# Start-up order of the input and parameter loads with the matmul engine's initial waits, and the slot of the dispatch exponential on the activation engine

A Trainium2 kernel in raw Bass, reviewed for correctness before it was run.

## The reference

~~~python
import numpy as np
import jax
import jax.numpy as jnp
def _softmax(x, axis=-1):
    return jax.nn.softmax(x, axis=axis)
def _gelu(x):
    return jax.nn.gelu(x, approximate=True)
def _silu(x):
    return jax.nn.silu(x)
def _sigmoid(x):
    return jax.nn.sigmoid(x)
def _layernorm(x, axis=-1, eps=1e-05):
    m = jnp.mean(x, axis=axis, keepdims=True)
    v = jnp.var(x, axis=axis, keepdims=True)
    return (x - m) / jnp.sqrt(v + eps)
def _scatter_add(tgt, idx, src, axis=0):
    return tgt.at[idx].add(src)
def _segment_sum(src, seg, n):
    return jax.ops.segment_sum(src, seg, n)
kernel_name = 'mk_early_fusion_d1_tok_img768_r4_543e65'
def setup_inputs(seed: int=0):
    np.random.seed(seed)
    _w = jnp.asarray
    def _rec_inputs():
        import jax
        import jax.numpy as jnp
        _rk = jax.random.key(seed)
        x = 7.57192e-06 + 1.00007 * jax.random.normal(jax.random.fold_in(_rk, 1), (32, 3, 224, 224), jnp.float32)
        txt = 0.00277252 + 1.14258 * jax.random.normal(jax.random.fold_in(_rk, 2), (32, 77, 192), jnp.float32)
        return (x, txt)
    x, txt = _rec_inputs()
    def _L0_tok_setup():
        import jax, jax.numpy as jnp
        import numpy as np
        from jax import lax
        P = 16
        S = 8
        key = jax.random.key(seed)
        k1, k2, k3, k4, k5 = jax.random.split(key, 5)
        B, C, H, W = (64, 3, 224, 224)
        D = 192
        patch_dim = C * P * P
        out = (H - P) // S + 1
        n_tok = out * out + 1
        return {'x': jax.random.normal(k1, (B, C, H, W), dtype=jnp.float32), 'w': jax.random.normal(k2, (D, patch_dim), dtype=jnp.float32) * 0.02, 'b': jax.random.normal(k3, (D,), dtype=jnp.float32) * 0.02, 'cls_token': jax.random.normal(k4, (1, 1, D), dtype=jnp.float32), 'pos_embedding': jax.random.normal(k5, (1, n_tok, D), dtype=jnp.float32)}
    _L0_tok_all = _L0_tok_setup()
    _L0_tok_in = {k: v for k, v in _L0_tok_all.items() if k in ('w', 'b', 'cls_token', 'pos_embedding')}
    del _L0_tok_all
    def _L0_attn_setup():
        import jax, jax.numpy as jnp
        import numpy as np
        import math
        DIM = 192
        NUM_HEADS = 12
        def _xavier_uniform(key, out_f, in_f):
            a = math.sqrt(6.0 / (in_f + out_f))
            return jax.random.uniform(key, (out_f, in_f), jnp.float32, -a, a)
        key = jax.random.key(seed)
        k_x, k_qw, k_qB, k_pw, k_pB = jax.random.split(key, 5)
        B, N = (16, 256)
        x = jax.random.normal(k_x, (B, N, DIM), jnp.float32)
        qkv_w = _xavier_uniform(k_qw, 3 * DIM, DIM)
        qkv_b = jnp.zeros((3 * DIM,), jnp.float32)
        qkv_B = jax.random.normal(k_qB, (3 * DIM, DIM), jnp.float32) * math.sqrt(1.0 / DIM)
        proj_w = _xavier_uniform(k_pw, DIM, DIM)
        proj_b = jnp.zeros((DIM,), jnp.float32)
        proj_B = jax.random.normal(k_pB, (DIM, DIM), jnp.float32) * math.sqrt(1.0 / DIM)
        return {'x': x, 'qkv_w': qkv_w, 'qkv_b': qkv_b, 'qkv_B': qkv_B, 'proj_w': proj_w, 'proj_b': proj_b, 'proj_B': proj_B}
    _L0_attn_all = _L0_attn_setup()
    _L0_attn_in = {k: v for k, v in _L0_attn_all.items() if k in ('qkv_w', 'qkv_b', 'qkv_B', 'proj_w', 'proj_b', 'proj_B')}
    del _L0_attn_all
    def _L0_ffn_setup():
        import jax, jax.numpy as jnp
        import numpy as np
        EPS = 1e-06
        def l2_normalize(x, axis):
            norm = jnp.sqrt(jnp.square(x).sum(axis=axis, keepdims=True))
            return x * (1.0 / (norm + EPS))
        key = jax.random.key(seed)
        ks = jax.random.split(key, 8)
        b, m, d = (32, 256, 192)
        n, p = (8, 4)
        h = d // 8
        X = jax.random.normal(ks[0], (b, m, d), dtype=jnp.float32)
        std_slot = float(np.sqrt(2.0 / (d + n * p)))
        slot_params = jax.random.normal(ks[1], (d, n, p), dtype=jnp.float32) * std_slot
        scale = jnp.ones((), dtype=jnp.float32)
        W_down = jax.random.normal(ks[2], (n, d, h), dtype=jnp.float32) * float(np.sqrt(1.0 / d))
        b_down = jnp.zeros((n, h), dtype=jnp.float32)
        W_up = jax.random.normal(ks[3], (n, h, d), dtype=jnp.float32) * float(np.sqrt(1.0 / h))
        b_up = jnp.zeros((n, d), dtype=jnp.float32)
        return {'X': X, 'slot_params': slot_params, 'scale': scale, 'W_down': W_down, 'b_down': b_down, 'W_up': W_up, 'b_up': b_up}
    _L0_ffn_all = _L0_ffn_setup()
    _L0_ffn_in = {k: v for k, v in _L0_ffn_all.items() if k in ('slot_params', 'scale', 'W_down', 'b_down', 'W_up', 'b_up')}
    del _L0_ffn_all
    return {'x': x, 'txt': txt, 'L0_tok_w': _L0_tok_in['w'], 'L0_tok_b': _L0_tok_in['b'], 'L0_tok_cls_token': _L0_tok_in['cls_token'], 'L0_tok_pos_embedding': _L0_tok_in['pos_embedding'], 'L0_attn_qkv_w': _L0_attn_in['qkv_w'], 'L0_attn_qkv_b': _L0_attn_in['qkv_b'], 'L0_attn_qkv_B': _L0_attn_in['qkv_B'], 'L0_attn_proj_w': _L0_attn_in['proj_w'], 'L0_attn_proj_b': _L0_attn_in['proj_b'], 'L0_attn_proj_B': _L0_attn_in['proj_B'], 'L0_ffn_slot_params': _L0_ffn_in['slot_params'], 'L0_ffn_scale': _L0_ffn_in['scale'], 'L0_ffn_W_down': _L0_ffn_in['W_down'], 'L0_ffn_b_down': _L0_ffn_in['b_down'], 'L0_ffn_W_up': _L0_ffn_in['W_up'], 'L0_ffn_b_up': _L0_ffn_in['b_up']}
def reference(x, txt, L0_tok_w, L0_tok_b, L0_tok_cls_token, L0_tok_pos_embedding, L0_attn_qkv_w, L0_attn_qkv_b, L0_attn_qkv_B, L0_attn_proj_w, L0_attn_proj_b, L0_attn_proj_B, L0_ffn_slot_params, L0_ffn_scale, L0_ffn_W_down, L0_ffn_b_down, L0_ffn_W_up, L0_ffn_b_up):
    import jax
    import jax.numpy as jnp
    def _L0_tok_ref(x, w, b, cls_token, pos_embedding):
        import jax, jax.numpy as jnp
        import numpy as np
        from jax import lax
        P = 16
        S = 8
        B = x.shape[0]
        patches = lax.conv_general_dilated_patches(x, filter_shape=(P, P), window_strides=(S, S), padding='VALID', dimension_numbers=('NCHW', 'OIHW', 'NCHW'))
        pd = patches.shape[1]
        patches = patches.reshape(B, pd, -1).transpose(0, 2, 1)
        tok = jnp.einsum('bnp,dp->bnd', patches, w) + b
        cls = jnp.broadcast_to(cls_token, (B, 1, tok.shape[-1]))
        out = jnp.concatenate([cls, tok], axis=1) + pos_embedding
        return out
    def _L0_attn_ref(x, qkv_w, qkv_b, qkv_B, proj_w, proj_b, proj_B):
        import jax, jax.numpy as jnp
        import numpy as np
        import math
        DIM = 192
        NUM_HEADS = 12
        def _xavier_uniform(key, out_f, in_f):
            a = math.sqrt(6.0 / (in_f + out_f))
            return jax.random.uniform(key, (out_f, in_f), jnp.float32, -a, a)
        B, N, C = x.shape
        hd = C // NUM_HEADS
        scale = hd ** (-0.5)
        qkv = x @ qkv_w.T + qkv_b
        qkv = qkv.reshape(B, N, 3, NUM_HEADS, hd).transpose(2, 0, 3, 1, 4)
        q, k, v = (qkv[0], qkv[1], qkv[2])
        attn = jnp.einsum('bhnd,bhmd->bhnm', q, k) * scale
        attn = jax.nn.softmax(attn, axis=-1)
        out = jnp.einsum('bhnm,bhmd->bhnd', attn, v)
        out = out.transpose(0, 2, 1, 3).reshape(B, N, C)
        return out @ proj_w.T + proj_b
    def _L0_ffn_ref(X, slot_params, scale, W_down, b_down, W_up, b_up):
        import jax, jax.numpy as jnp
        import numpy as np
        EPS = 1e-06
        def l2_normalize(x, axis):
            norm = jnp.sqrt(jnp.square(x).sum(axis=axis, keepdims=True))
            return x * (1.0 / (norm + EPS))
        b, m, d = X.shape
        _, n, p = slot_params.shape
        Xn = l2_normalize(X, axis=-1)
        sp = l2_normalize(slot_params, axis=1) * scale
        logits = jnp.einsum('bmd,dnp->bmnp', Xn, sp)
        D = jax.nn.softmax(logits, axis=1)
        C = jax.nn.softmax(logits.reshape(b, m, n * p), axis=2).reshape(b, m, n, p)
        X_tilde = jnp.einsum('bmd,bmnp->bnpd', Xn, D)
        H = jax.nn.gelu(jnp.einsum('bnpd,ndh->bnph', X_tilde, W_down) + b_down[None, :, None, :], approximate=False)
        Y_tilde = jnp.einsum('bnph,nhd->bnpd', H, W_up) + b_up[None, :, None, :]
        Y = jnp.einsum('bnpd,bmnp->bmd', Y_tilde, C)
        return Y
    h = _L0_tok_ref(x, L0_tok_w, L0_tok_b, L0_tok_cls_token, L0_tok_pos_embedding)
    h = jnp.concatenate([h, txt], axis=1)
    h = h + _L0_attn_ref(_layernorm(h, axis=-1), L0_attn_qkv_w, L0_attn_qkv_b, L0_attn_qkv_B, L0_attn_proj_w, L0_attn_proj_b, L0_attn_proj_B)
    h = h + _L0_ffn_ref(_layernorm(h, axis=-1), L0_ffn_slot_params, L0_ffn_scale, L0_ffn_W_down, L0_ffn_b_down, L0_ffn_W_up, L0_ffn_b_up)
    return h
_drawn_inputs = setup_inputs
def setup_inputs(seed=0):
    import zlib
    import numpy as np
    out = dict(_drawn_inputs(seed))
    spreads = {'L0_attn_qkv_b': (0.0, 0.1),
     'L0_attn_proj_b': (0.0, 0.1),
     'L0_ffn_b_down': (0.0, 0.478),
     'L0_ffn_b_up': (0.0, 0.1)}
    factors = {'L0_tok_b': 2.96, 'L0_ffn_slot_params': 8.0, 'L0_ffn_W_down': 8.0, 'L0_ffn_W_up': 3.389}
    for name, (base, spread) in spreads.items():
        noise = np.random.default_rng([zlib.crc32(name.encode()), seed]).standard_normal(out[name].shape)
        drawn = base * np.exp(spread * noise) if base else spread * noise
        out[name] = jnp.asarray(drawn.astype(out[name].dtype))
    for name, factor in factors.items():
        out[name] = (out[name] * factor).astype(out[name].dtype)
    return out
~~~

## The kernel before

This version passed the check below.

Parts that the change does not touch are left out, as marked.

~~~python
from contextlib import ExitStack
import concourse.bass as bass
from concourse import mybir
ALU = mybir.AluOpType
ACT = mybir.ActivationFunctionType
AX = mybir.AxisListType
F32 = mybir.dt.float32
BF16 = mybir.dt.bfloat16
C, IMG, P, S, D = 3, 224, 16, 8, 192
G = (IMG - P) // S + 1
BG = IMG // S
TXT = 77
NH, HD = 12, 16
NEXP, SLOTS, HID = 8, 4, 24
NS = NEXP * SLOTS
N = G * G + 1 + TXT
NT = 7
GR = 4
TG = GR * G
TGL = G * G - (NT - 1) * TG
TX = 7
TS = TG + TX
TL = N - (NT - 1) * TS
NP = N + 1
HF = NP // 2
KB = 6
KR = KB * HD
KS = KR + 2
NG = NH // 4
UNITS = NG * NT
TILES = UNITS * 4
Q_PARTS = (0, 0, 1, 1, 0, 2)
K_PARTS = (0, 1, 0, 1, 2, 0)
LN_EPS, L2_EPS = 1e-5, 1e-6
LIMIT = 36.0
ERF_NUM = (0.00022905065861350646, 0.0034082910107109506, 0.050955695062380861, 0.18520832239976145,
           1.128379143519084)
ERF_DEN = (-1.1791602954361697e-7, 0.000023547966471313185, 0.0010179625278914885, 0.014070470171167667,
           0.11098505178285362, 0.49746925110067538, 1.0)
ERF_MAX = 3.7439211627767994
PER = dict(
    x_loaded=48, txt_loaded=32, a_filled=22, a_drained=22, stats_done=7, a_chain=1, bound_chain=4, flag_ready=1, flag_seen=3, ln1_pool=2, xn_ready=1,
    hi_ready=6, r_ready=6, mid_ready=3, parts_ready=3, parts_written_0=16, parts_written_1=16, parts_written_2=16,
    group_loaded_0=192, group_loaded_1=192, group_loaded_2=192, m_loaded=384, shift_written=16,
    shift_loaded_0=16, shift_loaded_1=16, shift_loaded_2=16, s_filled=84, exp_done=84, pv_done=42, o_copied=6, o_bcast=6, o_guess=6, o_chain=7, o_ready=3,
    m_filled=86, m_drained=84, m_chain=2, shift_ready=1,
    c_filled=23, c_drained=23, c_chain=23, stats2_done=4, ln2_chain=5, ln2_pool=3, x2_ready=1, disp_exp=1, combine_ready=1, comb_exp=1, diag_ready=1,
    hidden_ready=1, out_written=80,
)
START = dict(c_drained=1, out_written=1)
def early_fusion(nc, B, t, scr_parts, scr_shift, out):
    with ExitStack() as ctx:
        def sb(name, shape, dt=F32):
            return ctx.enter_context(nc.sbuf_tensor(name, shape, dt))
        sem = {name: ctx.enter_context(nc.semaphore(name)) for name in PER}
        params_loaded = ctx.enter_context(nc.semaphore("params_loaded"))
        cls_placed = ctx.enter_context(nc.semaphore("cls_placed"))
        setup_dve = ctx.enter_context(nc.semaphore("setup_dve"))
        setup_pool = ctx.enter_context(nc.semaphore("setup_pool"))
        setup_done = ctx.enter_context(nc.semaphore("setup_done"))
        w_conv = sb("w_conv_sb", [128, 6, D])
        w_qk = sb("w_qk_sb", [96, 2, 2 * D])
        b_qk = sb("b_qk_sb", [128, 3])
        w_v = sb("w_v_sb", [97, 2, D])
        w_p = sb("w_p_sb", [128, 2, D])
        minus_first = sb("minus_first_sb", [128, 1])
        minus_last = sb("minus_last_sb", [128, 1])
        pos = sb("pos_sb", [TG, NT, D])
        slots = sb("slots_sb", [96, 2, NS])
        w_down = sb("w_down_sb", [96, 2, D])
        b_down = sb("b_down_sb", [96, 2])
# ... lines 72 to 81 left out
        held = sb("held", [1, 8])
        xa = sb("xa_sb", [128, 2, BG * G])
        xb = sb("xb_sb", [128, BG * G])
        h = sb("h", [TL, 2, NT, D])
        xn = sb("xn", [TL, NT, D])
# ... lines 87 to 116 left out
        sc2 = sb("sc2", [TL, 2, 8])
        lT = sb("lT", [NS, NP])
        nmax = sb("nmax", [NS, 1])
        dsum = sb("dsum", [NS, 1])
# ... lines 121 to 137 left out
        ps_s = ctx.enter_context(nc.psum_tensor("ps_s", [128, 2, 2, 512], F32))
        ps_o = ctx.enter_context(nc.psum_tensor("ps_o", [128, 2, 512], F32))
        ps_a = ctx.enter_context(nc.psum_tensor("ps_a", [128, 512], F32))
        ps_c = ctx.enter_context(nc.psum_tensor("ps_c", [128, 512], F32))
# ... lines 142 to 146 left out
        FILLS = {3: ("conv", 0), 6: ("proj", 0), 8: ("proj", 1), 9: ("conv", 1), 10: ("conv", 2), 11: ("proj", 2),
                 12: ("conv", 3), 15: ("proj", 3), 16: ("conv", 4), 18: ("conv", 5), 20: ("conv", 6),
                 21: ("x2T", 0), 22: ("x2T", 1), 23: ("x2T", 2), 25: ("x2T", 3), 27: ("logits", 0), 28: ("xnT", 0),
                 29: ("logits", 1), 30: ("xnT", 1), 31: ("lT", 0), 32: ("xnT", 2), 33: ("lT", 1), 34: ("xnT", 3),
                 36: ("qk", 0), 39: ("qk", 1), 42: ("qk", 2), 43: ("disp", 0), 45: ("qk", 3), 46: ("xt", 0),
                 48: ("xt", 1), 49: ("qk", 4), 51: ("hidden", 0), 52: ("qk", 5), 53: ("cT", 0), 56: ("v", 0),
                 59: ("cT", 1), 60: ("v", 1), 63: ("yt", 0), 64: ("bound", 0), 68: ("y", 0), 71: ("v", 2),
                 72: ("y", 1), 76: ("y", 2), 79: ("v", 3), 83: ("y", 3)}
        PREPARES = ("conv", "xnT", "qk", "v", "bound")
        AT = {fill: quarter for quarter, fill in FILLS.items()}
        a_order = [FILLS[q] for q in sorted(FILLS) if FILLS[q][0] in PREPARES]
        c_order = [FILLS[q] for q in sorted(FILLS) if FILLS[q][0] not in PREPARES]
        a_nth = {fill: n + 1 for n, fill in enumerate(a_order)}
        c_nth = {fill: n + 1 for n, fill in enumerate(c_order)}
        assert len(a_order) == PER["a_filled"] and len(c_order) == PER["c_filled"]
        pairs = [(0, 1), (2, 3), (4, 5), (6,)]
        quads = [(half, ts) for half in range(2) for ts in ((0, 1, 2, 3), (4, 5, 6))]
        block = ctx.enter_context(nc.Block())
        @block.sync
        def _(sp):
            load = lambda dst, src: sp.dma_start(dst, src).then_inc(params_loaded, 16)
            load(w_conv[:], t["w_conv"])
            load(w_qk[:], t["w_qk"])
            load(b_qk[:], t["b_qk"])
            load(w_v[:], t["w_v"])
            load(pos[:], t["pos"])
            load(tokb[:], t["tok_b"].partition_broadcast(TG))
            load(cls[:, :, :], t["cls"])
            load(ident[:], t["ident"])
            load(w_p[:], t["w_p"])
            load(slots[:], t["slots"])
            load(scale_c[:], t["slot_scale"].partition_broadcast(96))
            load(w_down[:], t["w_down"])
            load(b_down[:], t["b_down"])
            load(w_up[:], t["w_up"])
            load(b_up[:], t["b_up"])
            load(mask[:], t["expert_mask"])
            load(minus_first[:], t["minus_first"])
            load(minus_last[:], t["minus_last"])
            def load_x(a):
                sp.wait_ge(sem["a_filled"], upto("a_filled", a - 1, a_nth["conv", NT - 1]))
                src = t["x"][bass.ds(a, 1)].rearrange("a s p n -> p (a s) n")
                sp.dma_start(xa[:], src[0:128]).then_inc(sem["x_loaded"], 16)
                sp.dma_start(xb[0:64], src[128:192, 0]).then_inc(sem["x_loaded"], 16)
                sp.dma_start(xb[64:128], src[128:192, 1]).then_inc(sem["x_loaded"], 16)
            def load_txt(a, half):
                if not isinstance(a, int) or a >= 2:
                    sp.wait_ge(sem["c_drained"], upto("c_drained", a - 2, c_nth["proj", 3]))
                src = t["txt"][bass.ds(a, 1)].rearrange("a n d -> (a n) d")
                sp.dma_start(h[TG:TS, half, 0:NT - 1, :],
                             src[0:TX * (NT - 1)].rearrange("(t r) d -> r t d", r=TX)).then_inc(sem["txt_loaded"], 16)
                sp.dma_start(h[TGL + 1:TL, half, NT - 1, :], src[TX * (NT - 1):]).then_inc(sem["txt_loaded"], 16)
            def write_parts(a, half):
                for c in range(3):
                    if c == 0:
                        sp.wait_ge(sem["group_loaded_2"], upto("group_loaded_2", a, 0))
                    sp.wait_ge(sem["parts_ready"], upto("parts_ready", a, c + 1))
                    sp.dma_start(scr_parts[128 * c:128 * c + 128], parts[:, (half + c) % 2])\
                        .then_inc(sem[f"parts_written_{c}"], 16)
            def load_group(g, half, signal):
                for first, dst, which in ((0, Qs, Q_PARTS), (D, Ks, K_PARTS)):
                    src = scr_parts[first:first + D].rearrange("(h d) s n -> d h s n", d=HD)
                    for b, part in enumerate(which):
                        sp.dma_start(dst[HD * b:HD * b + HD, half], src[:, 4 * g:4 * g + 4, part])\
                            .then_inc(sem[signal], 16)
            def load_shift(g, half):
# ... lines 213 to 221 left out
            def send_shift(a, half):
                sp.wait_ge(sem["shift_ready"], upto("shift_ready", a, 1))
                sp.dma_start(scr_shift.rearrange("s h n -> h s n"), shift[:]).then_inc(sem["shift_written"], 16)
                sp.wait_ge(sem["shift_written"], upto("shift_written", a, 16))
                load_shift(0, half)
            def store(c):
                dst = out[bass.ds(c, 1)].rearrange("a n d -> (a n) d")
                sp.wait_ge(sem["c_drained"], upto("c_drained", c, c_nth["y", 3]))
                put = lambda d, s: sp.dma_start(d, s).then_inc(sem["out_written"], 16)
                put(dst[1:1 + TG * (NT - 1)].rearrange("(t p) d -> p t d", p=TG), y[0:TG, 0:NT - 1])
                put(dst[1 + TG * (NT - 1):1 + G * G], y[0:TGL, NT - 1])
                put(dst[0:1], y[TGL:TGL + 1, NT - 1])
                put(dst[1 + G * G:1 + G * G + TX * (NT - 1)].rearrange("(t r) d -> r t d", r=TX), y[TG:TS, 0:NT - 1])
                put(dst[1 + G * G + TX * (NT - 1):N], y[TGL + 1:TL, NT - 1])
            sp.sem_inc(sem["out_written"], START["out_written"])
            load_x(0)
            sp.wait_ge(setup_done, 1)
            for half in range(2):
                sp.dma_start(h[TGL:TGL + 1, half, NT - 1, :], cls[0:1, 0, :]).then_inc(cls_placed, 16)
            def step(i, prep, att, fin, parity, ahead=True):
                if att:
                    sp.wait_ge(sem["s_filled"], upto("s_filled", i, 0))
                    sp.wait_ge(sem["m_filled"], upto("m_filled", i, 84))
                    sp.wait_ge(sem["shift_written"], upto("shift_written", i, 16))
                    load_group(1, 1 - parity, "group_loaded_1")
                    load_shift(1, 1 - parity)
                if prep:
                    load_txt(i + 1, 1 - parity)
                    if ahead:
                        load_x(i + 2)
                if att:
                    sp.wait_ge(sem["s_filled"], upto("s_filled", i, 28))
# ... lines 254 to 261 left out
                if prep:
# ... lines 263 to 267 left out
                    with sp.Else():
                        sp.sem_inc(sem["m_loaded"], PER["m_loaded"])
                        sp.dma_start(scr_shift, t["no_shift"]).then_inc(sem["shift_written"], 16)
                        sp.dma_start(Qs[KR:KS, 1 - parity], t["no_shift"][:, 0:4]).then_inc(sem["shift_loaded_0"], 16)
                if fin:
                    store(i - 1)
            step(-1, True, False, False, 1)
# ... lines 275 to 284 left out
        def _(pe):
            mm = nc.tensor.matmul
            def prepare(a, fill, half):
                bank, (kind, k) = ps_a, fill
                pe.wait_ge(sem["a_drained"], upto("a_drained", a, a_nth[fill] - 1))
                if kind == "conv":
                    if k == 0:
                        pe.wait_ge(sem["x_loaded"], upto("x_loaded", a, 48))
                    g = 3 if k == NT - 1 else GR
                    r0 = GR * k
                    o = bank[0:g * G, 0:D]
                    for q, (dr, dc) in enumerate(((0, 0), (0, 1), (1, 0), (1, 1))):
                        last = mm(o, xa[:, dc, G * (r0 + dr):G * (r0 + dr + g)], w_conv[:, q],
                                  start=(q == 0), stop=False)
                    for dr in range(2):
                        last = mm(o, xb[:, G * (r0 + dr):G * (r0 + dr + g)], w_conv[:, 4 + dr],
                                  start=False, stop=(dr == 1))
                    last.then_inc(sem["a_filled"], 1)
                elif kind == "xnT":
                    if k == 0:
                        pe.wait_ge(sem["xn_ready"], upto("xn_ready", a, 1))
                    hf, tiles = quads[k]
                    for n, tile in enumerate(tiles):
                        last = nc.tensor.transpose(bank[0:96, n * TS:n * TS + rows(tile)],
                                                   xn[0:rows(tile), tile, 96 * hf:96 * hf + 96],
                                                   ident[0:rows(tile), 0:rows(tile)])
                    last.then_inc(sem["a_filled"], 1)
                elif kind == "qk":
                    c, hf = divmod(k, 2)
                    for kk in range(2):
                        last = mm(bank[:, 0:HF], w_qk[:, kk, 128 * c:128 * c + 128], xnT[0:96, kk, hf * HF:hf * HF + HF],
                                  start=(kk == 0), stop=(kk == 1))
                    last.then_inc(sem["a_filled"], 1)
                elif kind == "bound":
                    pe.wait_ge(sem["bound_chain"], upto("bound_chain", a, 1))
                    for c in range(3):
                        last = mm(bank[0:1, 128 * c:128 * c + 128], top[:, c, 0:1], ident[:], start=True, stop=True,
                                  skip_group_check=True)
                    last.then_inc(sem["a_filled"], 1)
                else:
                    for n, tile in enumerate(pairs[k]):
                        for kk in range(2):
                            kp = 96 + kk
                            last = mm(bank[0:TL, n * D:n * D + D], xnT[0:kp, kk, TS * tile:TS * tile + TL],
                                      w_v[0:kp, kk], start=(kk == 0), stop=(kk == 1), skip_group_check=True)
                    last.then_inc(sem["a_filled"], 1)
            def finish(c, fill):
                bank, (kind, k) = ps_c, fill
                pe.wait_ge(sem["c_drained"], upto("c_drained", c, c_nth[fill] - 1))
                if kind == "proj":
                    if k == 0:
                        pe.wait_ge(sem["o_ready"], upto("o_ready", c, 3))
                    for n, tile in enumerate(pairs[k]):
                        for slab in range(2):
                            last = mm(bank[0:TL, n * D:n * D + D], oT[:, slab, TS * tile:TS * tile + TL],
                                      w_p[:, slab], start=(slab == 0), stop=(slab == 1), skip_group_check=True)
                elif kind == "x2T":
                    if k == 0:
                        pe.wait_ge(sem["x2_ready"], upto("x2_ready", c, 1))
                    hf, tiles = quads[k]
                    for n, tile in enumerate(tiles):
# ... lines 346 to 348 left out
                elif kind == "logits":
                    for tile in quads[k][1]:
                        for kk in range(2):
                            last = mm(bank[0:TL, tile * NS:tile * NS + NS], x2T[:, kk, TS * tile:TS * tile + TL],
                                      slots[:, kk], start=(kk == 0), stop=(kk == 1), skip_group_check=True)
                elif kind == "lT":
                    for n, tile in enumerate(quads[k][1]):
                        last = nc.tensor.transpose(bank[0:NS, n * TS:n * TS + rows(tile)],
                                                   disp[0:rows(tile), tile], ident[0:rows(tile), 0:rows(tile)])
                elif kind == "disp":
                    pe.wait_ge(sem["diag_ready"], upto("diag_ready", c, 1))
                    for tile in range(NT):
                        last = mm(bank[0:TL, tile * NS:tile * NS + NS], lT[:, TS * tile:TS * tile + TL], diag[:],
                                  start=True, stop=True, skip_group_check=True)
                elif kind == "cT":
                    pe.wait_ge(sem["comb_exp"], upto("comb_exp", c, 1))
                    for n, tile in enumerate(quads[k][1]):
                        last = nc.tensor.transpose(bank[0:NS, n * TS:n * TS + rows(tile)], lc[0:rows(tile), tile],
# ... lines 367 to 377 left out
                elif kind == "yt":
                    pe.wait_ge(sem["hidden_ready"], upto("hidden_ready", c, 1))
                    for m in range(2):
                        last = mm(bank[0:NS, 0:D], hm[:, m], w_up[:, m], start=(m == 0), stop=(m == 1))
# ... lines 382 to 386 left out
            def scores(b, unit, j, half):
                g, tile = divmod(unit, NT)
                n = 4 * unit + j
                pe.wait_ge(sem["exp_done"], upto("exp_done", b, n - 1))
                if tile == 0 and j == 0:
                    pe.wait_ge(sem[f"group_loaded_{g}"], upto(f"group_loaded_{g}", b, 192))
                    pe.wait_ge(sem[f"shift_loaded_{g}"], upto(f"shift_loaded_{g}", b, 16))
                for hf in range(2):
                    last = mm(ps_s[0:rows(tile), n % 2, hf, 0:HF],
# ... lines 396 to 398 left out
            def weigh(b, unit, half, hf):
                g, tile = divmod(unit, NT)
                m = rows(tile)
                if hf == 0:
                    pe.wait_ge(sem["exp_done"], upto("exp_done", b, 4 * unit + 4))
                    if unit == 0:
                        pe.wait_ge(sem["a_drained"], upto("a_drained", b, a_nth["v", 3]))
                if tile == 0:
                    pe.wait_ge(sem["o_bcast"], upto("o_bcast", b, 2 * g - 1 + hf))
                for j in range(4):
                    last = mm(ps_o[32 * j:32 * j + HD + 1, hf, 0:HF], v[0:m, half, tile, 4 * g + j],
# ... lines 410 to 412 left out
            def maxima(a, half):
                pe.wait_ge(sem["group_loaded_0"], upto("group_loaded_0", a, 192))
                for head in range(NH):
                    g, j = divmod(head, 4)
                    if j == 0 and g:
                        pe.wait_ge(sem["m_loaded"], upto("m_loaded", a, 192 * g))
                    at = half if g == 0 else 1 - half
                    for tile in range(NT):
                        n = head * NT + tile
                        if n >= 2:
                            pe.wait_ge(sem["m_drained"], upto("m_drained", a, n - 1))
                        else:
                            pe.wait_ge(sem["exp_done"], upto("exp_done", a - 1, 84))
                        for hf in range(2):
                            lo = hf * (HF - 1)
# ... lines 428 to 430 left out
                for n, tiles in enumerate(((0, 1, 2, 3), (4, 5, 6))):
                    pe.wait_ge(sem["m_drained"], upto("m_drained", a, 84))
                    for q, tile in enumerate(tiles):
                        last = nc.tensor.transpose(ps_s[0:NH, 0, n, q * TS:q * TS + rows(tile)],
                                                   mx[0:rows(tile), tile], ident[0:rows(tile), 0:rows(tile)])
                    last.then_inc(sem["m_filled"], 1)
            def step(i, prep, att, fin, parity):
                for q in range(4 * UNITS):
                    unit, j = divmod(q, 4)
                    if att and unit + 1 < UNITS:
                        scores(i, unit + 1, j, parity)
                    if prep and q == 4 * (UNITS - 1):
                        pe.wait_ge(sem["flag_ready"], upto("flag_ready", i + 1, 1))
                        pe.sem_inc(sem["flag_seen"], 1)
                        with pe.If(pe.value_load(flag[0:1, 1 - parity:2 - parity]) > 0):
                            maxima(i + 1, 1 - parity)
                        with pe.Else():
                            pe.sem_inc(sem["m_filled"], PER["m_filled"])
                    if prep and unit + 1 == UNITS:
                        scores(i + 1, 0, j, 1 - parity)
                    if att and j in (1, 2):
                        weigh(i, unit, parity, j - 1)
                    if q in FILLS:
                        if FILLS[q][0] in PREPARES:
                            if prep:
                                prepare(i + 1, FILLS[q], 1 - parity)
                        elif fin:
                            finish(i - 1, FILLS[q])
            pe.wait_ge(setup_done, 1)
            step(-1, True, False, False, 1)
            step(0, True, True, False, 0)
            with pe.Fori(0, (B - 2) // 2) as j:
                step(2 * j + 1, True, True, True, 1)
                step(2 * j + 2, True, True, True, 0)
            step(B - 1, False, True, True, 1)
            step(B, False, False, True, 0)
        @block.scalar
        def _(act):
            def exps(b, unit, j, half):
                g, tile = divmod(unit, NT)
                m = rows(tile)
                n = 4 * unit + j
                act.wait_ge(sem["s_filled"], upto("s_filled", b, n + 1))
                if j == 0:
# ... lines 475 to 484 left out
            def copy_qk(a, k, half):
                c, hf = divmod(k, 2)
                act.wait_ge(sem["a_filled"], upto("a_filled", a, a_nth["qk", k]))
                if hf == 0:
                    act.wait_ge(sem["r_ready"], upto("r_ready", a, 2 * (c - 1)))
# ... lines 490 to 492 left out
            GUESS = {0: (29, 32), 1: (57, 60), NG - 1: (0, 1)}
# ... lines 494 to 499 left out
                    .then_inc(sem["c_drained"], 1)
            def step(i, prep, att, fin, parity):
                for q in range(4 * UNITS):
                    unit, j = divmod(q, 4)
                    if att and unit + 1 < UNITS:
                        exps(i, unit + 1, j, parity)
                    if prep and unit + 1 == UNITS:
                        exps(i + 1, 0, j, 1 - parity)
                    for g in GUESS:
                        if (att if g < NG - 1 else fin) and q in GUESS[g]:
                            guess(i if g < NG - 1 else i - 1, g, GUESS[g].index(q))
                    if prep and FILLS.get(q, ("", 0))[0] == "qk":
                        copy_qk(i + 1, FILLS[q][1], 1 - parity)
                    if fin and FILLS.get(q, ("", 0))[0] == "x2T":
                        copy_x2T(i - 1, FILLS[q][1])
                    if fin and q == AT["lT", 1] + 3:
                        act.wait_ge(sem["c_chain"], upto("c_chain", i - 1, 2))
                        nc.scalar.activation(lT[:, 0:N], lT[:, 0:N], ACT.Exp, bias=nmax[:], accum_out=dsum[:])\
                            .then_inc(sem["disp_exp"], 1)
                    if fin and q == AT["lT", 1] + 1:
                        act.wait_ge(sem["combine_ready"], upto("combine_ready", i - 1, 1))
                        nc.scalar.activation(lc[:], lc[:], ACT.Exp).then_inc(sem["comb_exp"], 1)
            act.preload_act_table_set("natural_log_exp_and_others")
            act.wait_ge(setup_done, 1)
            step(-1, True, False, False, 1)
            step(0, True, True, False, 0)
            with act.Fori(0, (B - 2) // 2) as j:
                step(2 * j + 1, True, True, True, 1)
                step(2 * j + 2, True, True, True, 0)
            step(B - 1, False, True, True, 1)
            step(B, False, False, True, 0)
        @block.vector
        def _(dve):
            V = nc.vector
# ... lines 534 to 536 left out
                ins.then_inc(setup_dve, 1)
                dve.wait_ge(setup_dve, made[0])
            dve.sem_inc(sem["c_drained"], START["c_drained"])
            V.memset(h[:].rearrange("p a t d -> p (a t d)"), 0.0)
            V.memset(xnT[0:96, :, N:NP], 0.0)
            V.memset(xnT[96:97], 1.0)
            V.memset(x2T[:, :, N:NP], 0.0)
            V.memset(Ks[KR:KS].rearrange("p a t d -> p (a t d)"), 1.0)
            V.memset(v[:, :, :, :, HD:HD + 1].rearrange("p a t g d -> p (a t g) d"), 1.0)
            V.memset(ps_o[:], 0.0)
            V.memset(neg[:], 0.0)
            V.memset(ve2[:, :, NT:8], 1.0)
            for n, value in enumerate((-0.5, 0.5, -1.0, LN_EPS, L2_EPS, float(D), 0.0)):
                last = V.memset(const[:, n], value)
            link(last)
            dve.wait_ge(params_loaded, 18 * 16)
            V.tensor_tensor(pos[:], pos[:], tokb[:].unsqueeze(1).to_broadcast([TG, NT, D]), ALU.add)
            V.tensor_tensor(cls[:, 0], cls[:, 0], cls[:, 1], ALU.add)
            V.tensor_scalar(w_qk[:, :, 0:D], w_qk[:, :, 0:D], HD ** -0.5, None, ALU.mult)
            V.tensor_scalar(b_qk[:, 0:1], b_qk[:, 0:1], HD ** -0.5, None, ALU.mult)
            V.tensor_scalar(b_qk[0:D - 128, 1:2], b_qk[0:D - 128, 1:2], HD ** -0.5, None, ALU.mult)
            link(V.tensor_tensor(sq[:], slots[:], slots[:], ALU.mult))
            link(V.tensor_reduce(nrm[:], sq[:].rearrange("p k (e s) -> p k s e", e=NEXP), axis=AX.X, op=ALU.add))
            dve.wait_ge(setup_pool, 1)
            link(V.tensor_scalar(nrm[:], nrm[:], L2_EPS, None, ALU.add))
            link(V.reciprocal(nrm[:], nrm[:]))
            link(V.tensor_scalar(nrm[:], nrm[:], scale_c[:], None, ALU.mult))
            for kk in range(2):
                last = V.tensor_tensor(slots[:, kk].rearrange("p (e s) -> p e s", e=NEXP),
                                       slots[:, kk].rearrange("p (e s) -> p e s", e=NEXP),
                                       nrm[:, kk].unsqueeze(1).to_broadcast([96, NEXP, SLOTS]), ALU.mult)
            last.then_inc(setup_done, 1)
            dve.wait_ge(cls_placed, 32)
            def prepare(a, fill, half):
                kind, k = fill
                if kind != "qk":
                    dve.wait_ge(sem["a_filled"], upto("a_filled", a, a_nth[fill]))
                if kind == "conv":
                    m = TGL if k == NT - 1 else TG
                    dve.wait_ge(sem["c_drained"], upto("c_drained", a - 2, c_nth["proj", k // 2]))
# ... lines 577 to 583 left out
                elif kind == "qk":
                    c, hf = divmod(k, 2)
                    cols = slice(hf * HF, hf * HF + HF)
                    buf = (half + c) % 2
                    dve.wait_ge(sem["a_drained"], upto("a_drained", a, a_nth[fill]))
                    before = (c + 1) % 3
                    dve.wait_ge(sem[f"parts_written_{before}"], upto(f"parts_written_{before}", a, 16 if c == 2 else 0))
# ... lines 591 to 596 left out
                elif kind == "bound":
                    V.tensor_copy(bound[:], ps_a[0:1, 0:2 * D]).then_inc(sem["a_drained"], 1)
                    dve.wait_ge(sem["a_drained"], upto("a_drained", a, a_nth[fill]))
                    V.tensor_tensor(bound[:, 0:D], bound[:, 0:D], bound[:, D:2 * D], ALU.mult)\
                        .then_inc(sem["bound_chain"], 1)
# ... lines 602 to 620 left out
            def stats1(a, tile, half):
                dve.wait_ge(sem["a_drained"], upto("a_drained", a, a_nth["conv", tile]))
                if tile == 0:
                    dve.wait_ge(sem["txt_loaded"], upto("txt_loaded", a, 32))
# ... lines 625 to 637 left out
            def factor2(c):
# ... lines 639 to 648 left out
                dve.wait_ge(sem["ln2_chain"], upto("ln2_chain", c, 5))
            def normalise(dst, src, agg, factor, ready):
                for tile in range(NT):
                    last = V.tensor_scalar(dst[:, tile], src[:, tile], agg[:, tile, 0:1], factor[:, tile:tile + 1],
                                           ALU.subtract, ALU.mult)
                last.then_inc(sem[ready], 1)
# ... lines 655 to 705 left out
            def finish(c, fill, half):
# ... lines 707 to 709 left out
                if kind == "proj":
                    n, t0 = len(pairs[k]), pairs[k][0]
                    drained(V.tensor_tensor(h2[:, t0:t0 + n], ps_c[0:TL, 0:n * D].rearrange("p (t d) -> p t d", d=D),
                                            h[:, half, t0:t0 + n], ALU.add))
                elif kind in ("lT", "cT"):
                    tiles = quads[k][1]
                    c0 = TS * tiles[0]
                    c1 = TS * tiles[-1] + rows(tiles[-1])
                    drained(V.tensor_copy((lT if kind == "lT" else cT)[:, c0:c1], ps_c[0:NS, 0:c1 - c0]))
                elif kind == "logits":
                    tiles = quads[k][1]
# ... lines 721 to 745 left out
            def tokens_max(c):
                dve.wait_ge(sem["c_drained"], upto("c_drained", c, c_nth["lT", 1]))
                chain(V.tensor_reduce(nmax[:], lT[:, 0:N], axis=AX.X, op=ALU.max, negate=True), c)
            def weights(c):
                dve.wait_ge(sem["disp_exp"], upto("disp_exp", c, 1))
# ... lines 751 to 775 left out
            DIVIDE = {0: (35, 37, 40), 1: (62, 66, 69), NG - 1: (2, 3, 4, 5)}
            COMBINE1, NORM1 = AT["conv", NT - 1], AT["conv", NT - 1] + 3
            COMBINE2, NORM2 = AT["proj", 3], AT["proj", 3] + 3
            WEIGHTS, GELU, BOUNDS = AT["lT", 1] + 5, (56, 57, 58), 58
            def step(i, prep, att, fin, parity):
                step_count[0] = 0
                for q in range(4 * UNITS):
                    unit, j = divmod(q, 4)
                    if prep and q == 4 * (UNITS - 1):
                        dve.wait_ge(sem["flag_ready"], upto("flag_ready", i + 1, 1))
                        dve.sem_inc(sem["flag_seen"], 1)
                        with dve.If(dve.value_load(flag[0:1, 1 - parity:2 - parity]) > 0):
                            maxima(i + 1)
                        with dve.Else():
                            dve.sem_inc(sem["m_drained"], PER["m_drained"])
                            dve.sem_inc(sem["m_chain"], PER["m_chain"])
                            dve.sem_inc(sem["shift_ready"], PER["shift_ready"])
                    if att and unit % NT == NT - 1 and j in (1, 2):
                        collect(i, unit // NT, j - 1)
                    if q in FILLS:
                        if FILLS[q][0] in PREPARES:
                            if prep and FILLS[q] != ("conv", 0):
                                prepare(i + 1, FILLS[q], 1 - parity)
                        elif fin and FILLS[q][0] != "x2T":
                            finish(i - 1, FILLS[q], 1 - parity)
                            if FILLS[q] == ("lT", 0):
                                less_slots_max(i - 1)
                            if FILLS[q] == ("lT", 1):
                                tokens_max(i - 1)
                    if prep and q == AT["proj", 0]:
                        prepare(i + 1, ("conv", 0), 1 - parity)
                    if prep and q >= AT["proj", 3]:
                        for tile in range(NT):
                            if q == max(AT["conv", tile], AT["proj", 3] + 1 + tile // 2):
                                stats1(i + 1, tile, 1 - parity)
                    if fin and FILLS.get(q, ("", 0))[0] == "proj":
                        stats2(i - 1, FILLS[q][1])
                    if fin and q == COMBINE2:
                        combine(st2, mv2, "stats2_done", "ln2_chain", i - 1, 1)
                    if fin and q == NORM2:
                        factor2(i - 1)
                        normalise(x2, h2, mv2, sc2[:, 1], "x2_ready")
                    if prep and q == COMBINE1:
                        combine(st, mv, "stats_done", "a_chain", i + 1, 0)
                    if prep and q == NORM1:
                        dve.wait_ge(sem["ln1_pool"], upto("ln1_pool", i + 1, 2))
                        normalise(xn, h[:, 1 - parity], mv, rstd, "xn_ready")
                    for g in DIVIDE:
                        if (att if g < NG - 1 else fin) and q in DIVIDE[g]:
                            divide(i if g < NG - 1 else i - 1, g, DIVIDE[g].index(q))
                    if fin and q == WEIGHTS:
# ... lines 827 to 841 left out
        def _(pool):
            G_ = nc.gpsimd
# ... lines 844 to 859 left out
            def split(a, c, half):
# ... lines 861 to 865 left out
                G_.tensor_tensor(parts[:, buf, 2], r[:, buf], parts[:, buf, 1], ALU.subtract)\
                    .then_inc(sem["parts_ready"], 1)
            def step(i, prep, att, fin, parity):
                if fin:
                    layernorm2(i - 1)
# ... lines 871 to 881 left out
def kernel(**inputs):
# ... lines 883 to 887 left out
    B = inp["x"].shape[0]
# ... lines 889 to 910 left out
    arrays = {
# ... lines 912 to 922 left out
        "minus_first": -np.tile(np.repeat([1.0, 0.0], HD), 4)[:, None].astype(f32),
        "minus_last": -np.tile(np.repeat([0.0, 1.0], HD), 4)[:, None].astype(f32),
# ... lines 925 to 930 left out
    t = {k[3:]: nc.dram_tensor(k, v.shape, mybir.dt.from_np(v.dtype), kind="ExternalInput").ap()
         for k, v in arrays.items()}
    scr_parts = nc.dram_tensor("scr_parts", [2 * D, 3, NP], BF16, kind="Internal").ap()
    scr_shift = nc.dram_tensor("scr_shift", [2, NH, NP], BF16, kind="Internal").ap()
    out = nc.dram_tensor("out", [B, N, D], F32, kind="ExternalOutput").ap()
# ... lines 936 to 939 left out
~~~

## The change

The kernel should start its first patch convolution without waiting for the whole parameter set-up. The first image and the convolution weights are loaded ahead of everything else, the weights get their own semaphore, and the matmul engine waits for the general set-up only at the first transpose. The token-axis exponential on the activation engine also moves one quarter earlier, so that the dispatch weights are ready sooner.

~~~diff
--- before.py
+++ after.py
@@ -52,8 +52,9 @@
     with ExitStack() as ctx:
         def sb(name, shape, dt=F32):
             return ctx.enter_context(nc.sbuf_tensor(name, shape, dt))
         sem = {name: ctx.enter_context(nc.semaphore(name)) for name in PER}
+        w_conv_loaded = ctx.enter_context(nc.semaphore("w_conv_loaded"))
         params_loaded = ctx.enter_context(nc.semaphore("params_loaded"))
         cls_placed = ctx.enter_context(nc.semaphore("cls_placed"))
         setup_dve = ctx.enter_context(nc.semaphore("setup_dve"))
         setup_pool = ctx.enter_context(nc.semaphore("setup_pool"))
@@ -163,10 +164,17 @@
         quads = [(half, ts) for half in range(2) for ts in ((0, 1, 2, 3), (4, 5, 6))]
         block = ctx.enter_context(nc.Block())
         @block.sync
         def _(sp):
+            def load_x(a):
+                sp.wait_ge(sem["a_filled"], upto("a_filled", a - 1, a_nth["conv", NT - 1]))
+                src = t["x"][bass.ds(a, 1)].rearrange("a s p n -> p (a s) n")
+                sp.dma_start(xa[:], src[0:128]).then_inc(sem["x_loaded"], 16)
+                sp.dma_start(xb[0:64], src[128:192, 0]).then_inc(sem["x_loaded"], 16)
+                sp.dma_start(xb[64:128], src[128:192, 1]).then_inc(sem["x_loaded"], 16)
+            load_x(0)
+            sp.dma_start(w_conv[:], t["w_conv"]).then_inc(w_conv_loaded, 16)
             load = lambda dst, src: sp.dma_start(dst, src).then_inc(params_loaded, 16)
-            load(w_conv[:], t["w_conv"])
             load(w_qk[:], t["w_qk"])
             load(b_qk[:], t["b_qk"])
             load(w_v[:], t["w_v"])
             load(pos[:], t["pos"])
@@ -182,14 +190,8 @@
             load(b_up[:], t["b_up"])
             load(mask[:], t["expert_mask"])
             load(minus_first[:], t["minus_first"])
             load(minus_last[:], t["minus_last"])
-            def load_x(a):
-                sp.wait_ge(sem["a_filled"], upto("a_filled", a - 1, a_nth["conv", NT - 1]))
-                src = t["x"][bass.ds(a, 1)].rearrange("a s p n -> p (a s) n")
-                sp.dma_start(xa[:], src[0:128]).then_inc(sem["x_loaded"], 16)
-                sp.dma_start(xb[0:64], src[128:192, 0]).then_inc(sem["x_loaded"], 16)
-                sp.dma_start(xb[64:128], src[128:192, 1]).then_inc(sem["x_loaded"], 16)
             def load_txt(a, half):
                 if not isinstance(a, int) or a >= 2:
                     sp.wait_ge(sem["c_drained"], upto("c_drained", a - 2, c_nth["proj", 3]))
                 src = t["txt"][bass.ds(a, 1)].rearrange("a n d -> (a n) d")
@@ -233,9 +235,8 @@
                 put(dst[0:1], y[TGL:TGL + 1, NT - 1])
                 put(dst[1 + G * G:1 + G * G + TX * (NT - 1)].rearrange("(t r) d -> r t d", r=TX), y[TG:TS, 0:NT - 1])
                 put(dst[1 + G * G + TX * (NT - 1):N], y[TGL + 1:TL, NT - 1])
             sp.sem_inc(sem["out_written"], START["out_written"])
-            load_x(0)
             sp.wait_ge(setup_done, 1)
             for half in range(2):
                 sp.dma_start(h[TGL:TGL + 1, half, NT - 1, :], cls[0:1, 0, :]).then_inc(cls_placed, 16)
             def step(i, prep, att, fin, parity, ahead=True):
@@ -301,8 +302,9 @@
                                   start=False, stop=(dr == 1))
                     last.then_inc(sem["a_filled"], 1)
                 elif kind == "xnT":
                     if k == 0:
+                        pe.wait_ge(setup_done, 1)
                         pe.wait_ge(sem["xn_ready"], upto("xn_ready", a, 1))
                     hf, tiles = quads[k]
                     for n, tile in enumerate(tiles):
                         last = nc.tensor.transpose(bank[0:96, n * TS:n * TS + rows(tile)],
@@ -455,9 +457,9 @@
                             if prep:
                                 prepare(i + 1, FILLS[q], 1 - parity)
                         elif fin:
                             finish(i - 1, FILLS[q])
-            pe.wait_ge(setup_done, 1)
+            pe.wait_ge(w_conv_loaded, 16)
             step(-1, True, False, False, 1)
             step(0, True, True, False, 0)
             with pe.Fori(0, (B - 2) // 2) as j:
                 step(2 * j + 1, True, True, True, 1)
@@ -511,9 +513,9 @@
                     if prep and FILLS.get(q, ("", 0))[0] == "qk":
                         copy_qk(i + 1, FILLS[q][1], 1 - parity)
                     if fin and FILLS.get(q, ("", 0))[0] == "x2T":
                         copy_x2T(i - 1, FILLS[q][1])
-                    if fin and q == AT["lT", 1] + 3:
+                    if fin and q == AT["lT", 1] + 2:
                         act.wait_ge(sem["c_chain"], upto("c_chain", i - 1, 2))
                         nc.scalar.activation(lT[:, 0:N], lT[:, 0:N], ACT.Exp, bias=nmax[:], accum_out=dsum[:])\
                             .then_inc(sem["disp_exp"], 1)
                     if fin and q == AT["lT", 1] + 1:
@@ -548,9 +550,9 @@
             V.memset(ve2[:, :, NT:8], 1.0)
             for n, value in enumerate((-0.5, 0.5, -1.0, LN_EPS, L2_EPS, float(D), 0.0)):
                 last = V.memset(const[:, n], value)
             link(last)
-            dve.wait_ge(params_loaded, 18 * 16)
+            dve.wait_ge(params_loaded, 17 * 16)
             V.tensor_tensor(pos[:], pos[:], tokb[:].unsqueeze(1).to_broadcast([TG, NT, D]), ALU.add)
             V.tensor_tensor(cls[:, 0], cls[:, 0], cls[:, 1], ALU.add)
             V.tensor_scalar(w_qk[:, :, 0:D], w_qk[:, :, 0:D], HD ** -0.5, None, ALU.mult)
             V.tensor_scalar(b_qk[:, 0:1], b_qk[:, 0:1], HD ** -0.5, None, ALU.mult)
~~~

## The check

The check is the build for the chip, then a run in the instruction-level simulator with its race detector on. The run must end, and the outputs must be finite and agree with the reference within bounds. The ways it can end:

A. it passes
B. a data race: two accesses to the same memory (SBUF, PSUM or DRAM) that nothing orders, a PSUM bank conflict among them
C. a semaphore race: a wait that different increments can meet, or an increment or clear that is not ordered with a wait and can change what the wait sees
D. deadlock or hang: instructions wait on each other for ever, whether the build finds the cycle, the simulator stops, or the run times out
E. NaN or inf turns up in an output or on the way
F. wrong values: finite, but they differ from the reference by more than the check allows
G. a read of memory that was never written or still holds another tile's data, or an access out of bounds
H. the build refuses the kernel: no space, an operand or instruction that the hardware rules do not allow, or a check of the builder such as low-precision accumulation
I. the chip stops the program with an error

## The review, before the run

**Matmul engine before set-up.** `step(-1, True, False, False, 1)` now begins after `pe.wait_ge(w_conv_loaded, 16)`.
- With `att` and `fin` false, only `prepare` fills run until quarter 80. The convolutions sit at 3, 9, 10, 12, 16, 18 and 20, and `("xnT", 0)` is at 28.
- A convolution reads `xa`, `xb` and `w_conv` and writes `ps_a`.
- The image is covered by `pe.wait_ge(sem["x_loaded"], upto("x_loaded", a, 48))`, which is three DMAs of 16. The weights are covered by the new wait, which has one DMA and the full 16. The Trainium skill's DMA page says only the full count means the data landed, and both waits ask for it.
- - The visible vector set-up changes `w_qk`, `b_qk`, `slots`, `pos` and `cls`, never `w_conv`.

**Everything else that set-up prepares.** `ident`, `w_qk`, `w_v`, `xnT`'s ones row, the `Ks` ones, `v`'s ones column and the zeroed `ps_o` are first used by this engine at quarter 28 or later. By then `pe.wait_ge(setup_done, 1)` in the `xnT` branch has passed. `scores` and `maxima` start at 80, and `weigh` and `finish` start in later steps. Repeating the wait inside the loop is harmless, because the visible code raises `setup_done` once and nothing lowers it.

**PSUM.** The early convolution 0 can overlap `V.memset(ps_o[:], 0.0)`. The tensors fill whole banks: `ps_s` four, `ps_o` two, `ps_a` one, `ps_c` one. There is therefore no shared bank. Convolution 1 waits for `a_drained` to reach 1, which the vector engine gives only after its set-up. At most one convolution runs ahead.

**Load counts.** The old list had 18 parameter loads. Removing `w_conv` leaves 17, and the wait is now `17 * 16`. This is exact, so no subset of the DMAs can meet it. A second wait for `18 * 16` in omitted code would hang. The visible synchronisation has the Pool set-up feeding `setup_pool` and gives no sign of one.

**`load_x(0)` moved up.** It already preceded the sync engine's `setup_done` wait, so no ordering against a set-up write is lost. Its `a_filled` threshold is the same expression as before. `load_x(1)` still waits for all seven convolutions of image 0, so `xa` and `xb` are not overwritten early and `x_loaded` is not raised early.

**Exponential moved from quarter 36 to 35.** This place deserves the least trust, because quarter 36 also holds `copy_qk(i + 1, 0)`.
- That copy came first in the old order. Its `a_filled` wait leads through the matmul engine to the vector engine's `xnT` drain at 34, which follows `tokens_max` at 33. It could have hidden an insufficient `c_chain` wait.
- The epilogue closes this. `step(B - 1, False, ...)` and `step(B, False, False, True, 0)` have no `copy_qk`, and there the exponential already depended on `c_chain` at 2 alone. That version passed the race detector.
- `tokens_max` waits for the `lT` drain before it reduces, so the chain covers both the `lT` copies and `nmax`. The in-place write comes after the reduction has read `lT`.
- `dsum` is safe: the previous item's `weights` precedes this item's `tokens_max` on the same engine.
- Later readers still wait on `disp_exp` (quarter 38) and `diag_ready` (quarter 43).

**Deadlock around the move.** The activation engine at 35 needs vector quarter 33, which needs matmul quarter 33. There `scores` uses n = 37 and waits for 36 exponentials, the last of which is issued at activation quarter 31. The attention collection at 25 and 26 needs only exponentials up to n = 28. The division at 35 comes after `tokens_max`. No dependency points back to activation quarter 36, so there is no cycle.

**Shapes, semaphores and numerics.** Access patterns, dtypes and arithmetic are unchanged. One more semaphore brings the named total to about 57, against the 256 on the core, of which some are reserved. The exponential stays in the preloaded table set.

Chances: A 90%, B 3%, C 1.5%, D 3%, E 0.5%, F 0.5%, G 0.5%, H 0.5%, I 0.5%.

Forecast: A

## The result

The version passed the check.

## Which parts matter

Each of these was run through the same check:

- the change without its part at lines 186 to 237 (from `def load_x(a):`) of the kernel before: failed with a data race ("RaceCondition: Single-core race (core 0) / WRITE(xa_sb) without proper synchronization with prior op READ(xa_sb) which is PE instruction #1, but this WRITE is only synchronized with PE instructions through #0. The current op is SDMA packets on HWDGE queue of SP (qSPDynamicHW) engines 0,1,2,3,4,5,6,7,8,9,10,11,12,13,14,15 (#21 on engine 0). / Prior Instruction I-1197 :  PE Matmult wait:S[x_loaded]>=48 out=[dt.float32@ps_a_set:[[512, 108], [1, 192]]] in=[dt.float32@w_conv_sb_set:[[1152, 128], [1, 192]], dt.float32@xa_sb_set:[[1512, 128], [1, 108]]] start_t")
- the change without its part at lines 459 to 459 (from `pe.wait_ge(setup_done, 1)`) of the kernel before: passed the check

## Why

**First image.** `load_x(0)` issues three DMAs of 16 each, and the convolution waits with `pe.wait_ge(sem["x_loaded"], upto("x_loaded", a, 48))`. The next load of `xa` and `xb`, `load_x(1)`, waits for `a_filled` through the seventh convolution of image 0. So the buffers are written once and read by seven convolutions before they are written again.

The run with the part at lines 186 to 237 left out shows how thin this is. That variant keeps the old definition and the old `load_x(0)` as well as the new early ones, so image 0 is loaded twice. The second load failed as a WRITE of `xa_sb` racing the first matmul.
- The tool's "#21 on engine 0" fits that call. Three image loads, `w_conv` and 17 parameter loads come first, so numbered from zero the second load of `xa` is 21. The zero-based reading is an inference.
- The wait inside `load_x` did not help. For a = 0 it asks for work of image -1, and the tool says the WRITE was "only synchronized with PE instructions through #0".
- Nothing makes the matmul engine wait for the second load. It needs `w_conv_loaded` and `x_loaded` at 48, which the first load meets, so it can be reading `xa` when the second load writes it. The old start would not order this either, because `setup_done` does not wait for an image load.

**Convolution weights.** `w_conv` left the `params_loaded` group, so `pe.wait_ge(w_conv_loaded, 16)` now carries its order. `x_loaded` at 48 could not, because the weight DMA does not raise it and is issued after the three image loads that do.

The variant that keeps `pe.wait_ge(setup_done, 1)` in that place also passed, although nothing then waits on `w_conv_loaded`. There `setup_done` follows `params_loaded`, whose loads were issued after `w_conv` on the same queue. The detector apparently accepts that indirect order. This does not show that the new wait is spare: a version with neither wait at the start was not run.

**The rest of set-up.** In `step(-1, ...)` the first matmul work that is not a convolution is `("xnT", 0)` at quarter 28. Its transposes now stand behind `pe.wait_ge(setup_done, 1)`, so this engine's uses of `ident`, the scaled `w_qk`, `w_v` and the memset buffers come after set-up. Dropping that line alone was not run.

**Count.** The `load(...)` list has 17 entries and the vector engine waits for `17 * 16`, which is 272. Leaving 18 * 16, or 288, would ask for more than those loads give, and the vector engine would not get past it. This was not run.

**Exponential at quarter 35.** It waits for `c_chain` at 2, and `tokens_max` at vector quarter 33 makes a chain step after the `lT` drain. In the epilogue of the version before, with `prep` false, no `copy_qk` stood in front of this exponential, so that wait already sufficed without `copy_qk`. The full change passed with the move in it. No run isolates the move, and the lines that produce the first chain step are left out above.

## On a chip

The pass does not show that the earlier start saves time, nor the order of DMA completions on a chip. By the Trainium skill's DMA page, completion is not FIFO per issuing engine and only the full 16 means the data has landed; in the code, `w_conv_loaded` (one DMA, wait 16) and `x_loaded` (three DMAs, wait 48 for the first image) each ask for the full count.

## The review in hindsight

The forecast was right. Three steps carried it: listing which fills run before quarter 28 and what they read, counting 17 loads against `17 * 16`, and noticing that the epilogue had already run the moved exponential without `copy_qk` ahead of it.

The place it trusted least, the move to quarter 35, held within the full pass, though no run isolates it.

On the image load the review rested on `load_x(1)` waiting for all seven convolutions of image 0, which is correct. It also noted that the `a_filled` threshold was unchanged. It did not say that for image 0 this wait orders nothing against the matmul engine, so safety depends on there being exactly one `load_x(0)`. The diff removes the old call, so this is an omission, not an error; the left-out run shows that this was a sensitive spot.

## What to carry to other kernels

When an engine is allowed to start before set-up ends, list each buffer its early work reads or writes and find what orders each access. A wait that used to cover everything may have been the only order for some of them. When a load is hoisted, check that the old call is gone and what its guard means on the first trip, since a guard on the previous item orders nothing there. A passing run with one wait replaced by a broader one does not show that the narrow wait is unnecessary.
